# A change to a kernel

A Trainium2 kernel in Tile for eight cores. Each change is traced through the code before it is run; then its result is given, and at the end why.

## The inputs

From the reference program:

~~~python
kernel_name = 'mk_adj_preln_d2_adj_512_3d8471'
def setup_float32(seed: int = 0):
    np.random.seed(seed)
    _w = jnp.asarray
    def _rec_inputs():
        import jax
        import jax.numpy as jnp
        _gk = jax.random.key(0)
        x = -0.0003929 + 0.9999 * jax.random.normal(jax.random.fold_in(_gk, 1), (64, 256, 512), jnp.float32)
        _a = jax.random.bernoulli(jax.random.fold_in(_gk, 2), 0.0625, (256, 256))
        _a = jnp.logical_or(_a, jnp.swapaxes(_a, -1, -2))
        _a = jnp.logical_or(_a, jnp.eye(256, dtype=bool))
        _af = _a.astype(jnp.float32)
        _af = _af * jax.random.uniform(jax.random.fold_in(_gk, 3), (256, 256), jnp.float32, 0.05, 1)
        adj = _af
        return x, adj
    x, adj = _rec_inputs()
    def _L0_gnn_setup():
        import jax, jax.numpy as jnp
        import numpy as np
        B, N, D, O = (8, 4096, 512, 512)
        key = jax.random.key(0)
        k1, k2, k3, k4 = jax.random.split(key, 4)
        x = jax.random.normal(k1, (B, N, D), dtype=jnp.float32)
        adj = jax.random.uniform(k2, (N, N), dtype=jnp.float32)
        weight = jax.random.normal(k3, (D, O), dtype=jnp.float32) * 0.02
        bias = jax.random.normal(k4, (O,), dtype=jnp.float32) * 0.02
        return {'x': x, 'adj': adj, 'weight': weight, 'bias': bias}
    _L0_gnn_all = _L0_gnn_setup()
    _L0_gnn_in = {k: v for k, v in _L0_gnn_all.items() if k in ('weight', 'bias', )}
    del _L0_gnn_all
    def _L1_gnn_setup():
        import jax, jax.numpy as jnp
        import numpy as np
        B, N, D, H = (4, 2048, 512, 8)
        HD = D // H
        key = jax.random.key(0)
        ks = jax.random.split(key, 10)
        x = jax.random.normal(ks[0], (B, N, D), dtype=jnp.float32)
        adj = (jax.random.uniform(ks[1], (N, N)) < 0.1).astype(jnp.float32)
        s = 1.0 / np.sqrt(D)
        Wq = jax.random.normal(ks[2], (D, D), dtype=jnp.float32) * s
        Wk = jax.random.normal(ks[3], (D, D), dtype=jnp.float32) * s
        Wv = jax.random.normal(ks[4], (D, D), dtype=jnp.float32) * s
        Wo = jax.random.normal(ks[5], (D, D), dtype=jnp.float32) * s
        bq = jnp.zeros((D,), jnp.float32)
        bk = jnp.zeros((D,), jnp.float32)
        bv = jnp.zeros((D,), jnp.float32)
        bo = jnp.zeros((D,), jnp.float32)
        return {'x': x, 'adj': adj, 'Wq': Wq, 'bq': bq, 'Wk': Wk, 'bk': bk, 'Wv': Wv, 'bv': bv, 'Wo': Wo, 'bo': bo}
    _L1_gnn_all = _L1_gnn_setup()
    _L1_gnn_in = {k: v for k, v in _L1_gnn_all.items() if k in ('Wq', 'bq', 'Wk', 'bk', 'Wv', 'bv', 'Wo', 'bo', )}
    del _L1_gnn_all
    return {
        "x": x,
        "adj": adj,
        "L0_gnn_weight": _L0_gnn_in["weight"],
        "L0_gnn_bias": _L0_gnn_in["bias"],
        "L1_gnn_Wq": _L1_gnn_in["Wq"],
        "L1_gnn_bq": _L1_gnn_in["bq"],
        "L1_gnn_Wk": _L1_gnn_in["Wk"],
        "L1_gnn_bk": _L1_gnn_in["bk"],
        "L1_gnn_Wv": _L1_gnn_in["Wv"],
        "L1_gnn_bv": _L1_gnn_in["bv"],
        "L1_gnn_Wo": _L1_gnn_in["Wo"],
        "L1_gnn_bo": _L1_gnn_in["bo"],
    }
def setup_inputs():
    return {k: jnp.asarray(v).astype(jnp.bfloat16) for k, v in setup_float32(0).items()}
~~~

## The kernel

This version passes the check below.

~~~python
from functools import partial
from concourse import mybir
from concourse.libnrt import PhysicalAddress, get_dma_mask_from_physical, logical_to_physical_core_id
from concourse.masks import make_identity
BF = mybir.dt.bfloat16
F32 = mybir.dt.float32
ALU = mybir.AluOpType
ACTF = mybir.ActivationFunctionType
EPS = 1e-5
NB = 8
LO, HI = 1e-30, 1e30
def input_shard_spec():
    return {"x": (("core_a", "core_b", "hbm"), None, None)}
class K:
    pass
PE, ACT, DVE, POOL = "pe", "act", "dve", "pool"
LAT = {PE: 0.22, ACT: 0.17, DVE: 0.13, POOL: 0.13}
class Buf:
    def __init__(self, tag):
        self.tag, self.ops, self.tile = tag, [], None
class Op:
    def __init__(self, eng, dur, fn, deps, allocs, batch, rel, alts):
        self.eng, self.dur, self.fn, self.deps, self.allocs, self.batch, self.rel = eng, dur, fn, deps, allocs, batch, rel
        self.alts = [(eng, dur, fn)] + list(alts)
        while hasattr(fn, "func"):
            fn = fn.func
        self.kind, self.wait = fn.__name__, len(deps)
        self.succ, self.height, self.start, self.end = [], 0.0, None, None
class Graph:
    def __init__(self, depth):
        self.ops, self.depth, self.filler = [], depth, None
    def op(self, eng, dur, fn, deps=(), allocs=(), uses=(), batch=0, rel=0.0, alts=()):
        o = Op(eng, dur, fn, [d for d in deps if d], list(allocs), batch, rel, alts)
        for d in o.deps:
            d.succ.append(o)
        for a in list(allocs) + list(uses):
            a.ops.append(o)
        self.ops.append(o)
        return o
    def order(self, offset, bias):
        for o in reversed(self.ops):
            o.height = o.dur + LAT[o.eng] + max((n.height for n in o.succ), default=0.0)
        for o in self.ops:
            o.key = offset[max(o.batch, 0)] - o.height + bias.get(o.kind, 0.0)
        free = {PE: 0.0, ACT: 0.0, DVE: 0.0, POOL: 0.0}
        turns, todo, out = {}, [o for o in self.ops if not o.wait], []
        while todo:
            cand = []
            for o in todo:
                least, blocked = o.rel, False
                for a in o.allocs:
                    t = turns.setdefault(a.tag, [])
                    n = self.depth[a.tag]
                    if len(t) >= n:
                        for u in t[len(t) - n].ops:
                            if u.end is None:
                                blocked = True
                                break
                            least = max(least, u.end + LAT[u.eng])
                    if blocked:
                        break
                if blocked:
                    continue
                best = None
                for eng, dur, fn in o.alts:
                    est = max([free[eng], least] + [d.end + (LAT[d.eng] if d.eng != eng else 0.06) for d in o.deps])
                    if best is None or est + dur < best[0] + best[2] - 0.1:
                        best = (est, eng, dur, fn)
                cand.append((best, o))
            first = min(c[0][0] for c in cand)
            way, o = min((c for c in cand if c[0][0] <= first + 0.05), key=lambda c: c[1].key)
            est, o.eng, o.dur, o.fn = way
            gap = est - free[PE]
            if o.eng == PE and self.filler and gap > 0.45:
                a = Buf("pA")
                t = turns.setdefault("pA", [])
                least = max([free[PE], 0.8] + [u.end + LAT[u.eng] for u in t[-self.depth["pA"]].ops if u.end is not None] if len(t) >= self.depth["pA"] else [free[PE], 0.8])
                clear = len(t) < self.depth["pA"] or all(u.end is not None for u in t[-self.depth["pA"]].ops)
                n = int((est - 0.1 - least) / 0.14)
                if clear and n > 0:
                    f = Op(PE, n * 0.14, partial(self.filler, n), [], [a], 0, 0.0, [])
                    f.start, f.end = least, least + n * 0.14
                    a.ops.append(f)
                    t.append(a)
                    out.append(f)
                    free[PE] = f.end
                    continue
            o.start, o.end = est, est + o.dur
            free[o.eng] = o.end
            for a in o.allocs:
                turns[a.tag].append(a)
            todo.remove(o)
            for n in o.succ:
                n.wait -= 1
                if not n.wait:
                    todo.append(n)
            out.append(o)
        out.sort(key=lambda o: o.start)
        return out
def loads(tc, k, ins):
    nc = tc.nc
    c = k.const
    x = ins["x"]
    def load_x(b, eng):
        k.x[b] = k.xp.tile([128, 2, 512], BF, name="xt")
        src = x[b].rearrange("(t p) d -> p t d", p=128)
        if b == 0:
            nc.sync.dma_start(out=k.x[b][:, 0], in_=src[:, 0])
            nc.scalar.dma_start(out=k.x[b][:, 1], in_=src[:, 1])
        else:
            eng.dma_start(out=k.x[b][:], in_=src)
    def weight(key, eng):
        w = c.tile([128, 4, 512], BF, name=key)
        eng.dma_start(out=w[:], in_=ins[key].rearrange("(c p) o -> p c o", p=128))
        return w
    def rowb(key, eng):
        t = c.tile([128, 512], BF, name=key + "r")
        eng.dma_start(out=t[:], in_=ins[key].rearrange("(a d) -> a d", a=1).to_broadcast([128, 512]))
        return t
    def colb(key, eng):
        t = c.tile([128, 4], BF, name=key + "c")
        with nc.allow_non_contiguous_dma("bias columns"):
            eng.dma_start(out=t[:], in_=ins[key].rearrange("(c p) -> p c", p=128))
        return t
    load_x(0, nc.sync)
    k.adj = c.tile([128, 2, 256], BF, name="adj")
    nc.scalar.dma_start(out=k.adj[:], in_=ins["adj"].rearrange("(t p) m -> p t m", p=128))
    k.W0 = weight("L0_gnn_weight", nc.scalar)
    k.b0 = rowb("L0_gnn_bias", nc.sync)
    load_x(1, nc.sync)
    k.Wq = weight("L1_gnn_Wq", nc.sync)
    k.bq = colb("L1_gnn_bq", nc.scalar)
    k.bkr = colb("L1_gnn_bk", nc.scalar)
    k.Wk = weight("L1_gnn_Wk", nc.sync)
    k.Wv = weight("L1_gnn_Wv", nc.sync)
    load_x(2, nc.sync)
    k.bv = colb("L1_gnn_bv", nc.sync)
    k.bo = rowb("L1_gnn_bo", nc.sync)
    k.Wo = weight("L1_gnn_Wo", nc.sync)
    for b in range(3, NB):
        load_x(b, nc.sync)
def setup(tc, k, g):
    nc = tc.nc
    c = k.const
    k.ident = c.tile([128, 128], BF, name="ident")
    make_identity(nc, k.ident[:])
    k.mhalf = c.tile([128, 2], F32, name="mhalf")
    nc.gpsimd.memset(k.mhalf[:], -0.5)
    k.ones = c.tile([128, 1], F32, name="ones")
    nc.gpsimd.memset(k.ones[:], 1.0)
    k.va = []
    for i in range(3):
        va = c.tile([128, 2, 8, 65], BF, name=f"va{i}")
        nc.gpsimd.memset(va[:, :, :, 64:65], 1.0)
        k.va.append(va)
    k.mean = c.tile([128, 128], BF, name="mean")
    nc.gpsimd.memset(k.mean[:], 1.0 / 128)
    zero = c.tile([128, 256], BF, name="zero")
    nc.vector.memset(zero[:], 0.0)
    def filler(n):
        ps = k.pA.tile([128, 512], F32, name="pa")
        for _ in range(n):
            nc.tensor.matmul(ps[:, 0:256], lhsT=zero[:, 0:128], rhs=zero[:], start=True, stop=True)
    g.filler = filler
    k.rc = c.tile([128, NB, 2, 8], F32, name="rca")
    k.mask = c.tile([128, 2, 256], F32, name="mask")
    k.adjT = c.tile([128, 2, 256], BF, name="adjT")
    k.ET = c.tile([128, 2, 256], BF, name="ET")
    k.bq8 = c.tile([128, 4], F32, name="bq8")
    k.bk = c.tile([128, 4], F32, name="bkf")
    k.bob = c.tile([128, 512], F32, name="bob")
    mx = c.tile([128, 2], F32, name="mmx")
    em = c.tile([128, 2, 256], BF, name="em")
    bvb = c.tile([128, 4, 128], BF, name="bvb")
    def flip(src, buf):
        def fn():
            buf.tile = k.pT.tile([128, 4, 256], BF, name="pt")
            for t in range(2):
                for m in range(2):
                    nc.tensor.transpose(buf.tile[:, m, t * 128:(t + 1) * 128], src[:, t, m * 128:(m + 1) * 128], k.ident[:])
        return fn
    b1, b2, b3 = Buf("pT"), Buf("pT"), Buf("pA")
    o = g.op(PE, 0.4, flip(k.adj, b1), allocs=[b1], batch=-2, rel=3.2)
    k.o_adjT = g.op(DVE, 0.35, lambda: nc.vector.tensor_copy(k.adjT[:], b1.tile[:, 0:2, :]), [o], uses=[b1], batch=-2)
    def mask():
        nc.vector.tensor_scalar(k.mask[:], k.adj[:], -1.0, 1.0, op0=ALU.mult, op1=ALU.add)
        nc.vector.tensor_scalar(k.mask[:], k.mask[:], -1e9, None, op0=ALU.mult)
        nc.vector.reduce_max(mx[:], k.mask[:], axis=mybir.AxisListType.X)
        nc.vector.tensor_scalar(mx[:], mx[:], -1.0, None, op0=ALU.mult)
    def expmask():
        for t in range(2):
            nc.scalar.activation(em[:, t, :], k.mask[:, t, :], ACTF.Exp, bias=mx[:, t:t + 1])
    o = g.op(DVE, 1.9, mask, rel=7.0)
    o = g.op(ACT, 2.0, expmask, [o])
    o = g.op(PE, 0.4, flip(em, b2), [o], allocs=[b2])
    k.o_ET = g.op(DVE, 0.35, lambda: nc.vector.tensor_copy(k.ET[:], b2.tile[:, 0:2, :]), [o], uses=[b2])
    def cols():
        nc.gpsimd.tensor_scalar(k.bq8[:], k.bq[:], 0.125, None, op0=ALU.mult)
        nc.gpsimd.tensor_copy(k.bk[:], k.bkr[:])
    k.o_bqk = g.op(POOL, 0.4, cols, rel=7.0)
    o = g.op(POOL, 1.0, lambda: nc.gpsimd.tensor_copy(bvb[:], k.bv[:].unsqueeze(2).to_broadcast([128, 4, 128])), rel=12.0)
    def bob():
        b3.tile = k.pA.tile([128, 512], F32, name="pa")
        for i in range(4):
            nc.tensor.matmul(b3.tile[:], lhsT=bvb[:, i, :], rhs=k.Wo[:, i, :], start=(i == 0), stop=(i == 3))
    o = g.op(PE, 1.05, bob, [o], allocs=[b3], rel=14.5)
    k.o_bob = g.op(DVE, 0.6, lambda: nc.vector.tensor_tensor(k.bob[:], b3.tile[:], k.bo[:], op=ALU.add), [o], uses=[b3])
def batch(tc, k, g, b, cc, out):
    nc = tc.nc
    V, A, P = nc.vector, nc.scalar, nc.gpsimd
    xt = k.x[b]
    arrive = [3.5, 6.5, 11.5, 15.0][b] if b < 4 else 18.0
    def op(eng, dur, fn, deps=(), allocs=(), uses=(), rel=0.0, alts=()):
        return g.op(eng, dur, fn, deps, allocs, uses, b, rel, alts)
    def copy(eng, out, in_):
        (A.copy if eng == ACT else V.tensor_copy)(out, in_)
    def wk(tag):
        return Buf(tag)
    SH = {"hn": ([128, 2, 512], BF), "xpb": ([128, 2, 512], F32), "yT": ([128, 4, 256], BF), "x2": ([128, 2, 512], BF), "h2": ([128, 2, 512], BF), "h2T": ([128, 4, 256], BF),
          "x2b": ([128, 2, 512], F32), "qT": ([128, 4, 256], BF), "kT": ([128, 4, 256], BF), "PT": ([128, 8, 2, 256], BF), "on": ([128, 2, 512], BF), "oT": ([128, 4, 256], BF), "res": ([128, 2, 512], BF)}
    def new(buf):
        if buf.tag == "pA":
            buf.tile = k.pA.tile([128, 512], F32, name="pa")
        elif buf.tag == "pT":
            buf.tile = k.pT.tile([128, 4, 256], BF, name="pt")
        elif buf.tag == "pS":
            buf.tile = k.pS.tile([128, 2, 2, 256], F32, name="ps")
        else:
            buf.tile = k.pools[buf.tag].tile(*SH[buf.tag], name=buf.tag)
        return buf.tile
    def layernorm(which, src, dst, deps, uses, rel=0.0):
        w = {}
        def stats(t):
            def fn():
                w["st", t] = k.sm.tile([128, 6], F32, name="st")
                w["mv", t] = k.sm.tile([128, 2], F32, name="mv")
                V.bn_stats(w["st", t][:], src()[:, t, :])
                V.bn_aggr(w["mv", t][:], w["st", t][:])
            return fn
        def root(t):
            def fn():
                rs = w["rs", t] = k.sm.tile([128, 1], F32, name="rs")
                P.tensor_scalar(rs[:], w["mv", t][:, 1:2], EPS, None, op0=ALU.add)
                P.tensor_tensor(rs[:], rs[:], k.mhalf[:, 0:1], op=ALU.pow)
            return fn
        def apply(t):
            def fn():
                if t == 0:
                    new(dst)
                d = dst.tile[:, t, :]
                V.tensor_scalar(d, src()[:, t, :], w["mv", t][:, 0:1], w["rs", t][:], op0=ALU.subtract, op1=ALU.mult)
                V.tensor_scalar(d, d, 0.0, None, op0=ALU.max)
            return fn
        done = []
        for t in range(2):
            fns = [stats(t), root(t), apply(t)]
            for f, n in zip(fns, ("stats", "root", "apply")):
                f.__name__ = n + which
            o = op(DVE, 0.75, fns[0], [deps[t]], uses=uses, rel=rel)
            o = op(POOL, 0.95, fns[1], [o])
            done.append(op(DVE, 0.6, fns[2], [o] + done, allocs=[dst] if t == 0 else [], uses=uses + ([dst] if t else [])))
        return done
    hn, xpb, yT, x2, h2, h2T, x2b = (wk(n) for n in ("hn", "xpb", "yT", "x2", "h2", "h2T", "x2b"))
    o_hn = layernorm("1", lambda: xt, hn, [None, None], [], arrive)
    def f_xpb(t):
        def fn():
            if t == 0:
                new(xpb)
            P.tensor_tensor(xpb.tile[:, t, :], xt[:, t, :], k.b0[:], op=ALU.add)
        return fn
    early = b < EARLY
    if early:
        o_xpb = [None, None]
    else:
        o = op(POOL, 1.03, f_xpb(0), rel=arrive + 1, allocs=[xpb])
        o_xpb = [o, op(POOL, 1.03, f_xpb(1), [o], rel=arrive + 1, uses=[xpb])]
    o_yT = []
    for h in range(2):
        ps = Buf("pA")
        def f_adj(h=h, ps=ps):
            new(ps)
            for c2 in range(2):
                c = h * 2 + c2
                for m in range(2):
                    nc.tensor.matmul(ps.tile[:, c2 * 256:(c2 + 1) * 256], lhsT=hn.tile[:, m, c * 128:(c + 1) * 128], rhs=k.adjT[:, m, :], start=(m == 0), stop=(m == 1))
        def f_yT(eng, h=h, ps=ps):
            if h == 0:
                new(yT)
            copy(eng, yT.tile[:, 2 * h:2 * h + 2, :], ps.tile[:].rearrange("p (a b) -> p a b", a=2))
        o = op(PE, 0.53, f_adj, o_hn + [k.o_adjT], [ps], [hn])
        o_yT.append(op(ACT, 0.5, partial(f_yT, ACT), [o] + o_yT, [yT] if h == 0 else [], [ps] + ([yT] if h else []), alts=[(DVE, 0.62, partial(f_yT, DVE))]))
    o_x2, o_x2b = [], []
    for t in range(2):
        ps = Buf("pA")
        def f_lin(t=t, ps=ps):
            new(ps)
            if early:
                nc.tensor.matmul(ps.tile[:], lhsT=k.mean[:], rhs=k.b0[:], start=True, stop=False)
            for c in range(4):
                nc.tensor.matmul(ps.tile[:], lhsT=yT.tile[:, c, t * 128:(t + 1) * 128], rhs=k.W0[:, c, :], start=(c == 0 and not early), stop=(c == 3))
        def f_x2(t=t, ps=ps):
            if t == 0:
                new(x2)
            V.tensor_tensor(x2.tile[:, t, :], ps.tile[:], (xt if early else xpb.tile)[:, t, :], op=ALU.add)
        o = op(PE, 1.32 if early else 1.05, f_lin, o_yT, [ps], [yT], rel=6.5)
        o_x2.append(op(DVE, 0.6, f_x2, [o, o_xpb[t]] + o_x2, [x2] if t == 0 else [], [ps] + ([] if early else [xpb]) + ([x2] if t else [])))
    o_h2 = layernorm("2", lambda: x2.tile, h2, o_x2, [x2])
    for t in range(2):
        def f_x2b(t=t):
            if t == 0:
                new(x2b)
            P.tensor_tensor(x2b.tile[:, t, :], x2.tile[:, t, :], k.bob[:], op=ALU.add)
        o_x2b.append(op(POOL, 1.03, f_x2b, [o_x2[t], k.o_bob] + o_x2b, [x2b] if t == 0 else [], [x2] + ([x2b] if t else [])))
    def transposed(src, dst, deps):
        pt, done, prev = Buf("pT"), [], None
        for t in range(2):
            def f_tr(t=t):
                if t == 0:
                    new(pt)
                for c in range(4):
                    nc.tensor.transpose(pt.tile[:, c, t * 128:(t + 1) * 128], src.tile[:, t, c * 128:(c + 1) * 128], k.ident[:])
            def f_cp(eng, t=t):
                if t == 0:
                    new(dst)
                s = slice(t * 128, (t + 1) * 128)
                copy(eng, dst.tile[:, :, s], pt.tile[:, :, s])
            prev = op(PE, 0.29, f_tr, deps[t] + [prev], [pt] if t == 0 else [], [src] + ([pt] if t else []))
            done.append(op(DVE, 0.35, partial(f_cp, DVE), [prev] + done, [dst] if t == 0 else [], [pt] + ([dst] if t else []), alts=[(ACT, 0.5, partial(f_cp, ACT))]))
        return done
    o_h2T = transposed(h2, h2T, [[o_h2[0]], [o_h2[1]]])
    qT, kT, va = wk("qT"), wk("kT"), wk("va")
    o_q, o_k = [], []
    for ee in range(2):
        for dst, W, bias, scale, done, rel in ((qT, k.Wq, k.bq8, 0.125, o_q, 9.0), (kT, k.Wk, k.bk, 1.0, o_k, 10.5)):
            ps = Buf("pA")
            def f_qk(ee=ee, W=W, ps=ps):
                new(ps)
                for e2 in range(2):
                    e = ee * 2 + e2
                    for c in range(4):
                        nc.tensor.matmul(ps.tile[:, e2 * 256:(e2 + 1) * 256], lhsT=W[:, c, e * 128:(e + 1) * 128], rhs=h2T.tile[:, c, :], start=(c == 0), stop=(c == 3))
            def f_ev(eng, ee=ee, dst=dst, bias=bias, scale=scale, ps=ps):
                if ee == 0:
                    new(dst)
                for e2 in range(2):
                    e = ee * 2 + e2
                    src = ps.tile[:, e2 * 256:(e2 + 1) * 256]
                    if eng == ACT:
                        A.activation(dst.tile[:, e, :], src, ACTF.Identity, bias=bias[:, e:e + 1], scale=scale)
                    else:
                        V.tensor_scalar(dst.tile[:, e, :], src, scale, bias[:, e:e + 1], op0=ALU.mult, op1=ALU.add)
            o = op(PE, 1.05, f_qk, o_h2T, [ps], [h2T], rel=rel)
            done.append(op(ACT, 0.74, partial(f_ev, ACT), [o, k.o_bqk] + done, [dst] if ee == 0 else [], [ps] + ([dst] if ee else []), alts=[(DVE, 0.82, partial(f_ev, DVE))]))
    o_v = []
    for t in range(2):
        ps = Buf("pA")
        def f_v(t=t, ps=ps):
            new(ps)
            for c in range(4):
                nc.tensor.matmul(ps.tile[:], lhsT=h2T.tile[:, c, t * 128:(t + 1) * 128], rhs=k.Wv[:, c, :], start=(c == 0), stop=(c == 3))
        def f_ve(eng, t=t, ps=ps):
            copy(eng, k.va[b % 3][:, t, :, 0:64], ps.tile[:].rearrange("p (h d) -> p h d", h=8))
        o = op(PE, 1.05, f_v, o_h2T, [ps], [h2T], rel=12.0)
        o_v.append(op(ACT, 0.5, partial(f_ve, ACT), [o] + o_v, [va] if t == 0 else [], [ps] + ([va] if t else []), alts=[(DVE, 0.62, partial(f_ve, DVE))]))
    PT, on, oT, res = (wk(n) for n in ("PT", "on", "oT", "res"))
    o_P = {}
    parts = [slice(0, 128), slice(128, 256)] if b == NB - 1 else [slice(0, 256)]
    last = None
    for part in parts:
        for hp in range(4):
            ps = Buf("pS")
            n = part.stop - part.start
            def f_S(hp=hp, ps=ps, part=part, n=n):
                new(ps)
                for m in range(2):
                    for par in range(2):
                        r = slice(par * 64, par * 64 + 64)
                        nc.tensor.matmul(ps.tile[:, par, m, 0:n], lhsT=kT.tile[r, hp, m * 128:(m + 1) * 128], rhs=qT.tile[r, hp, part], start=True, stop=True)
            def f_exp(hp=hp, ps=ps, part=part, n=n, alloc=last is None):
                if alloc:
                    new(PT)
                A.activation(PT.tile[:, 2 * hp:2 * hp + 2, :, part], ps.tile[:, :, :, 0:n], ACTF.Exp)
            def f_mul(hp=hp, part=part, n=n):
                if n == 256:
                    p = PT.tile[:, 2 * hp:2 * hp + 2].rearrange("p h m q -> p h (m q)")
                    V.tensor_tensor(p, p, k.ET[:].rearrange("p m q -> p (m q)").unsqueeze(1).to_broadcast([128, 2, 512]), op=ALU.mult)
                else:
                    p = PT.tile[:, 2 * hp:2 * hp + 2, :, part]
                    V.tensor_tensor(p, p, k.ET[:, :, part].unsqueeze(1).to_broadcast([128, 2, 2, n]), op=ALU.mult)
            o = op(PE, 0.2 + 0.3 * n / 256, f_S, [o_q[hp // 2], o_k[hp // 2]], [ps], [qT, kT])
            last = op(ACT, 0.09 + 0.83 * n / 256, f_exp, [o, last], [PT] if last is None else [], [ps] + ([PT] if last else []))
            m = op(DVE, 0.08 + 0.54 * n / 256, f_mul, [last, k.o_ET], uses=[PT])
            for t in range(2):
                if part.start <= 128 * t < part.stop:
                    o_P[hp, t] = m
    rc = k.rc[:, b]
    o_on = {}
    first = None
    for t in range(2):
        for gg in range(2):
            po = Buf("pA")
            def f_AV(gg=gg, t=t, po=po):
                new(po)
                for j in range(4):
                    for m in range(2):
                        nc.tensor.matmul(po.tile[:, 65 * j:65 * j + 65], lhsT=PT.tile[:, 4 * gg + j, m, t * 128:(t + 1) * 128], rhs=k.va[b % 3][:, m, 4 * gg + j, :], start=(m == 0), stop=(m == 1))
            def f_on(gg=gg, t=t, po=po, alloc=first is None):
                if alloc:
                    new(on)
                r = rc[:, t, 4 * gg:4 * gg + 4]
                o4 = po.tile[:, 0:260].rearrange("p (h d) -> p h d", h=4)
                V.reciprocal(r, o4[:, :, 64])
                V.tensor_tensor(on.tile[:, t, 256 * gg:256 * gg + 256].rearrange("p (h d) -> p h d", h=4), o4[:, :, 0:64], r.unsqueeze(2).to_broadcast([128, 4, 64]), op=ALU.mult)
            o = op(PE, 0.3, f_AV, [o_P[2 * gg, t], o_P[2 * gg + 1, t]] + o_v, [po], [PT, va])
            o_on[t, gg] = op(DVE, 0.5, f_on, [o, first], [on] if first is None else [], [po] + ([on] if first else []))
            first = first or o_on[t, gg]
    o_oT = transposed(on, oT, [[o_on[t, 0], o_on[t, 1]] for t in range(2)])
    o_r = []
    for t in range(2):
        ps = Buf("pA")
        def f_wo(t=t, ps=ps):
            new(ps)
            for c in range(4):
                nc.tensor.matmul(ps.tile[:], lhsT=oT.tile[:, c, t * 128:(t + 1) * 128], rhs=k.Wo[:, c, :], start=(c == 0), stop=(c == 3))
        def f_res(t=t, ps=ps):
            if t == 0:
                new(res)
            V.tensor_tensor(res.tile[:, t, :], ps.tile[:], x2b.tile[:, t, :], op=ALU.add)
        o = op(PE, 1.05, f_wo, [o_oT[t]], [ps], [oT])
        o_r.append(op(DVE, 0.62, f_res, [o, o_x2b[t]] + o_r, [res] if t == 0 else [], [ps, x2b] + ([res] if t else [])))
    op(POOL, 0.6, lambda: deliver(tc, k, cc, b, res.tile, out), o_r, uses=[res])
def layernorm_relu(tc, k, src, dst):
    nc = tc.nc
    st = k.sm.tile([128, 2, 6], F32, name="st")
    mv = k.sm.tile([128, 2, 2], F32, name="mv")
    rs = k.sm.tile([128, 2], F32, name="rs")
    for t in range(2):
        nc.vector.bn_stats(st[:, t, :], src[:, t, :])
        nc.vector.bn_aggr(mv[:, t, :], st[:, t, :])
    nc.gpsimd.tensor_scalar(rs[:], mv[:, :, 1], EPS, None, op0=ALU.add)
    nc.gpsimd.tensor_tensor(rs[:], rs[:], k.mhalf[:], op=ALU.pow)
    for t in range(2):
        nc.vector.tensor_scalar(dst[:, t, :], src[:, t, :], mv[:, t, 0:1], rs[:, t:t + 1], op0=ALU.subtract, op1=ALU.mult)
    nc.vector.tensor_scalar(dst[:], dst[:], 0.0, None, op0=ALU.max)
def phase1(tc, k, b):
    nc = tc.nc
    xt = k.x[b]
    hn = k.wk.tile([128, 2, 512], BF, name="hn")
    layernorm_relu(tc, k, xt, hn)
    xpb = k.wk.tile([128, 2, 512], F32, name="xpb")
    nc.gpsimd.tensor_tensor(xpb[:], xt[:], k.b0[:].unsqueeze(1).to_broadcast([128, 2, 512]), op=ALU.add)
    yT = k.wk.tile([128, 4, 256], BF, name="yT")
    for cc in range(2):
        ps = k.pA.tile([128, 512], F32, name="pa")
        for c2 in range(2):
            c = cc * 2 + c2
            for m in range(2):
                nc.tensor.matmul(ps[:, c2 * 256:(c2 + 1) * 256], lhsT=hn[:, m, c * 128:(c + 1) * 128], rhs=k.adjT[:, m, :], start=(m == 0), stop=(m == 1))
        nc.scalar.copy(yT[:, 2 * cc:2 * cc + 2, :], ps[:].rearrange("p (a b) -> p a b", a=2))
    x2 = k.wk.tile([128, 2, 512], BF, name="x2")
    for t in range(2):
        ps = k.pA.tile([128, 512], F32, name="pa")
        for c in range(4):
            nc.tensor.matmul(ps[:], lhsT=yT[:, c, t * 128:(t + 1) * 128], rhs=k.W0[:, c, :], start=(c == 0), stop=(c == 3))
        nc.vector.tensor_tensor(x2[:, t, :], ps[:], xpb[:, t, :], op=ALU.add)
    h2 = k.wk.tile([128, 2, 512], BF, name="h2")
    layernorm_relu(tc, k, x2, h2)
    k.x2b[b] = k.wk.tile([128, 2, 512], F32, name="x2b")
    nc.gpsimd.tensor_tensor(k.x2b[b][:], x2[:], k.bob[:].unsqueeze(1).to_broadcast([128, 2, 512]), op=ALU.add)
    h2T = k.wk.tile([128, 4, 256], BF, name="h2T")
    pt = k.pT.tile([128, 4, 256], BF, name="pt")
    for t in range(2):
        for c in range(4):
            nc.tensor.transpose(pt[:, c, t * 128:(t + 1) * 128], h2[:, t, c * 128:(c + 1) * 128], k.ident[:])
    nc.scalar.copy(h2T[:], pt[:])
    qT = k.wk.tile([128, 4, 256], BF, name="qT")
    kT = k.wk.tile([128, 4, 256], BF, name="kT")
    for dst, W, bias, scale in ((qT, k.Wq, k.bq8, 0.125), (kT, k.Wk, k.bk, 1.0)):
        for ee in range(2):
            ps = k.pA.tile([128, 512], F32, name="pa")
            for e2 in range(2):
                e = ee * 2 + e2
                for c in range(4):
                    nc.tensor.matmul(ps[:, e2 * 256:(e2 + 1) * 256], lhsT=W[:, c, e * 128:(e + 1) * 128], rhs=h2T[:, c, :], start=(c == 0), stop=(c == 3))
            for e2 in range(2):
                e = ee * 2 + e2
                nc.scalar.activation(dst[:, e, :], ps[:, e2 * 256:(e2 + 1) * 256], ACTF.Identity, bias=bias[:, e:e + 1], scale=scale)
    va = k.va[b % 2]
    for t in range(2):
        ps = k.pA.tile([128, 512], F32, name="pa")
        for c in range(4):
            nc.tensor.matmul(ps[:], lhsT=h2T[:, c, t * 128:(t + 1) * 128], rhs=k.Wv[:, c, :], start=(c == 0), stop=(c == 3))
        nc.scalar.copy(va[:, t, :, 0:64], ps[:].rearrange("p (h d) -> p h d", h=8))
    k.qT[b], k.kT[b] = qT, kT
def probs_safe(tc, k, b, PT):
    nc = tc.nc
    qT, kT = k.qT[b], k.kT[b]
    for t in range(2):
        for g in range(2):
            ps = k.pS.tile([128, 2, 2, 256], F32, name="ps")
            for j in range(2):
                for par in range(2):
                    r = slice(par * 64, par * 64 + 64)
                    nc.tensor.matmul(ps[:, par, j, :], lhsT=qT[r, 2 * g + j, t * 128:(t + 1) * 128], rhs=kT[r, 2 * g + j, :], start=True, stop=True)
            mx = k.sm.tile([128, 4], F32, name="mx")
            nm = k.sm.tile([128, 4], F32, name="nm")
            sc = k.wk.tile([128, 4, 256], F32, name="sc")
            P = k.wk.tile([128, 4, 256], BF, name="P")
            for h in range(4):
                nc.vector.tensor_tensor_reduce(out=sc[:, h, :], in0=ps[:, h % 2, h // 2, :], in1=k.mask[:, t, :], scale=1.0, scalar=-3.0e38, op0=ALU.add, op1=ALU.max, accum_out=mx[:, h:h + 1])
            nc.vector.tensor_scalar(nm[:], mx[:], -1.0, None, op0=ALU.mult)
            for h in range(4):
                nc.scalar.activation(P[:, h, :], sc[:, h, :], ACTF.Exp, bias=nm[:, h:h + 1])
            pt = k.pT.tile([128, 4, 2, 128], BF, name="pt")
            for h in range(4):
                for m in range(2):
                    nc.tensor.transpose(pt[:, h, m, :], P[:, h, m * 128:(m + 1) * 128], k.ident[:])
            nc.vector.tensor_copy(PT[:, 4 * g:4 * g + 4, :, t * 128:(t + 1) * 128], pt[:])
def phase2(tc, k, b):
    nc = tc.nc
    PT = k.wk.tile([128, 8, 2, 256], BF, name="PT")
    probs_safe(tc, k, b, PT)
    va = k.va[b % 2]
    on = k.wk.tile([128, 2, 512], BF, name="on")
    rc = k.sm.tile([128, 2, 8], F32, name="rc")
    for t in range(2):
        for g in range(2):
            pa = k.pA.tile([128, 512], F32, name="pa")
            po = pa[:, 0:260].rearrange("p (h d) -> p h d", h=4)
            for j in range(4):
                for m in range(2):
                    nc.tensor.matmul(po[:, j, :], lhsT=PT[:, 4 * g + j, m, t * 128:(t + 1) * 128], rhs=va[:, m, 4 * g + j, :], start=(m == 0), stop=(m == 1))
            r = rc[:, t, 4 * g:4 * g + 4]
            nc.vector.reciprocal(r, po[:, :, 64])
            nc.vector.tensor_tensor(on[:, t, 256 * g:256 * g + 256].rearrange("p (h d) -> p h d", h=4), po[:, :, 0:64], r.unsqueeze(2).to_broadcast([128, 4, 64]), op=ALU.mult)
    oT = k.wk.tile([128, 4, 256], BF, name="oT")
    pt = k.pT.tile([128, 4, 256], BF, name="pt")
    for t in range(2):
        for c in range(4):
            nc.tensor.transpose(pt[:, c, t * 128:(t + 1) * 128], on[:, t, c * 128:(c + 1) * 128], k.ident[:])
    nc.scalar.copy(oT[:], pt[:])
    res = k.rp.tile([128, 2, 512], BF, name="res")
    for t in range(2):
        ps = k.pA.tile([128, 512], F32, name="pa")
        for c in range(4):
            nc.tensor.matmul(ps[:], lhsT=oT[:, c, t * 128:(t + 1) * 128], rhs=k.Wo[:, c, :], start=(c == 0), stop=(c == 3))
        nc.vector.tensor_tensor(res[:, t, :], ps[:], k.x2b[b][:, t, :], op=ALU.add)
    return res
def place(arm):
    rank = arm.logical % 8
    base = arm.logical - rank
    root = PhysicalAddress.from_phys(logical_to_physical_core_id(base))
    return rank, base, root, lambda r: get_dma_mask_from_physical(logical_to_physical_core_id(base + r), root.phys)
def guard(tc, k, cc):
    nc = tc.nc
    rc = k.rc[:].rearrange("p b t h -> p (b t h)")
    ok = k.const.tile([128, NB * 16], F32, name="ok")
    mn = k.const.tile([128, 1], F32, name="mn")
    nc.vector.tensor_scalar(ok[:], rc, HI, None, op0=ALU.is_le)
    nc.vector.scalar_tensor_tensor(ok[:], rc, LO, ok[:], op0=ALU.is_ge, op1=ALU.mult)
    nc.vector.tensor_reduce(mn[:], ok[:], op=ALU.min, axis=mybir.AxisListType.X)
    flag = k.const.tile([128, 1], F32, name="flag")
    nc.vector.tensor_copy(flag[:], mn[:])
    cc.remote_dma_broadcast_einops(k.flags[:], flag[:], remote_sem=cc.sems[NB + 1], repeat="R p f -> S p R f")
    cc.wait_inc(cc.sems[NB + 1], 16, acquire=[k.flags[:]])
    al = k.const.tile([128, 1], F32, name="al")
    nc.vector.tensor_reduce(al[:], k.flags[:].rearrange("p r f -> p (r f)"), op=ALU.min, axis=mybir.AxisListType.X)
    ps = k.pA.tile([128, 512], F32, name="pa")
    nc.tensor.matmul(ps[0:1, 0:1], lhsT=al[:], rhs=k.ones[:], start=True, stop=True)
    cnt = k.const.tile([1, 1], mybir.dt.int32, name="cnt")
    nc.vector.tensor_copy(cnt[:], ps[0:1, 0:1])
    return nc.values_load(cnt[0:1, 0:1], min_val=0, max_val=128)
def redo(tc, k, cc, out):
    nc = tc.nc
    E = mybir.EngineType
    for b in range(NB):
        phase1(tc, k, b)
        res = phase2(tc, k, b)
        for arm in tc.SwitchCoreId([E.Pool, E.SP], n=128):
            rank, base, root, mask = place(arm)
            if rank == 0:
                nc.sync.dma_start(out=out[b].rearrange("(t p) d -> p t d", p=128), in_=res[:])
            else:
                cc.remote_dma(k.again[rank - 1, b].rearrange("(t p) d -> p t d", p=128), res[:], remote_sem=cc.sems[NB + 2], pid=root.pnc, routing_id=root.rid, dma_engine_mask=mask(rank))
    for arm in tc.SwitchCoreId([E.Pool, E.SP], n=128):
        rank, base, root, mask = place(arm)
        if rank == 0:
            cc.wait_inc(cc.sems[NB + 2], NB * sum(mask(r).bit_count() for r in range(1, 8)), acquire=[k.again[:]])
            nc.sync.dma_start(
                out=out[NB:8 * NB].rearrange("(r b) n d -> r (b n d)", b=NB).rearrange("r (p e) -> p r e", p=128),
                in_=k.again[:].rearrange("r b n d -> r (b n d)").rearrange("r (p e) -> p r e", p=128))
def deliver(tc, k, cc, b, res, out):
    nc = tc.nc
    E = mybir.EngineType
    parts = [(b, slice(0, 2))] if b < NB - 1 else [(b, slice(0, 1)), (b + 1, slice(1, 2))]
    for arm in tc.SwitchCoreId([E.Pool, E.SP, E.Activation] if b == NB - 1 else [E.Pool, E.SP], n=128):
        rank, base, root, mask = place(arm)
        inc = sum(mask(r).bit_count() for r in range(1, 8))
        if rank == 0 and b == 0:
            cc.wait_entry_barrier(synchronizes=[k.slots[0][:]])
        for sem, T in parts:
            rows = slice(T.start * 128, T.stop * 128)
            if rank == 0:
                (nc.sync if b < NB - 1 else nc.scalar).dma_start(out=out[b, rows].rearrange("(t p) d -> p t d", p=128), in_=res[:, T])
                cc.wait_inc(cc.sems[sem], inc, acquire=[k.slots[sem][:]])
                nc.sync.dma_start(
                    out=out.rearrange("(r b) n d -> b r n d", b=NB)[b, 1:8, rows].rearrange("r n d -> r (n d)").rearrange("r (p e) -> p r e", p=128),
                    in_=k.slots[sem].rearrange("r n d -> r (n d)").rearrange("r (p e) -> p r e", p=128))
            else:
                cc.remote_dma(k.slots[sem][rank - 1].rearrange("(t p) d -> p t d", p=128), res[:, T], remote_sem=cc.sems[sem], pid=root.pnc, routing_id=root.rid, dma_engine_mask=mask(rank))
EARLY = 2
BIAS = {'<lambda>': 4.95, 'f_cp': 11.57, 'f_x2b': -12.81, 'stats2': -5.84, 'f_yT': 13.09, 'f_qk': 2.01, 'expmask': -4.39, 'fn': 2.55, 'root2': -2.2, 'f_on': -10.59, 'f_wo': 3.91, 'mask': -4.11, 'f_x2': 7.73, 'f_exp': -4.82, 'root1': 2.08, 'f_S': -8.97, 'f_ev': 15.63, 'f_tr': -2.59, 'apply1': -1.99, 'f_ve': 6.61, 'f_v': 5.58, 'f_res': 4.02, 'f_lin': 13.67, 'f_adj': -0.81, 'cols': -7.25, 'apply2': -2.04, 'f_mul': 1.86, 'f_AV': 4.19, 'bob': 3.58, 'stats1': -1.42}
OFFSET = [0, 9.34, 20.2, 27.44, 42.53, 74.53, 81.04, 91.19]
DEPTH = {"hn": 3, "xpb": 3, "yT": 2, "x2": 2, "h2": 2, "h2T": 2, "x2b": 3, "qT": 2, "kT": 2, "PT": 2, "on": 2, "oT": 2, "res": 3, "va": 3, "pA": 5, "pT": 1, "pS": 1}
def kernel(tc, ins, outs):
    nc = tc.nc
    out = outs[0]
    k = K()
    k.x, k.x2b, k.qT, k.kT = {}, {}, {}, {}
    from contextlib import ExitStack
    with ExitStack() as es:
        k.const = es.enter_context(tc.tile_pool(name="const", bufs=1))
        k.xp = es.enter_context(tc.tile_pool(name="xp", bufs=NB))
        k.sm = es.enter_context(tc.tile_pool(name="sm", bufs=6))
        k.wk = es.enter_context(tc.tile_pool(name="wk", bufs=2))
        k.rp = es.enter_context(tc.tile_pool(name="rp", bufs=3))
        k.pools = {n: (k.rp if d == 3 else k.wk) for n, d in DEPTH.items()}
        for n in ("pA", "pT", "pS"):
            setattr(k, n, es.enter_context(tc.psum_pool(name=n, bufs=DEPTH[n])))
        k.slots = [nc.dram_tensor(f"slots{b}", [7, 256 if b < NB - 1 else 128, 512], BF) for b in range(NB + 1)]
        k.again = nc.dram_tensor("again", [7, NB, 256, 512], BF)
        k.flags = k.const.tile([128, 8, 1], F32, name="flags")
        with tc.collective(replica_groups=[list(range(8))], shared_outs=[s[:] for s in k.slots] + [k.again[:], k.flags[:]], sems=NB + 3) as cc:
            g = Graph(DEPTH)
            with tc.manual_schedule():
                loads(tc, k, ins)
                setup(tc, k, g)
                for b in range(NB):
                    batch(tc, k, g, b, cc, out)
                for o in g.order(OFFSET, BIAS):
                    o.fn()
            good = guard(tc, k, cc)
            with tc.If(good < 128):
                redo(tc, k, cc, out)
~~~

## The check

Each version is built for the chip and then run in the instruction-level simulator with its race detector on. The run must end, and the outputs must be finite and agree with the reference within bounds. A version can fail by a data race, a semaphore race, a deadlock, NaN or inf, wrong values, a read of memory that it has not written, or a refusal by the build. The simulator fills memory that was never written with NaN and refuses most reads of bytes that still belong to an earlier tile. Tile gives a tile its slot at its first write; tiles of one tag take their slots in the order in which the code first writes them, while other ready work may be reordered; a deadlock over slots is found when the kernel is built.

## Change 1, to the kernel above

~~~diff
--- before.py
+++ after.py
@@ -181,19 +181,25 @@
         return fn
     b1, b2, b3 = Buf("pT"), Buf("pT"), Buf("pA")
     o = g.op(PE, 0.4, flip(k.adj, b1), allocs=[b1], batch=-2, rel=3.2)
-    k.o_adjT = g.op(DVE, 0.35, lambda: nc.vector.tensor_copy(k.adjT[:], b1.tile[:, 0:2, :]), [o], uses=[b1], batch=-2)
+    def f_adjT(eng):
+        (nc.scalar.copy if eng == ACT else nc.vector.tensor_copy)(k.adjT[:], b1.tile[:, 0:2, :])
+    k.o_adjT = g.op(DVE, 0.35, partial(f_adjT, DVE), [o], uses=[b1], batch=-2, alts=[(ACT, 0.5, partial(f_adjT, ACT))])
     def mask():
-        nc.vector.tensor_scalar(k.mask[:], k.adj[:], -1.0, 1.0, op0=ALU.mult, op1=ALU.add)
-        nc.vector.tensor_scalar(k.mask[:], k.mask[:], -1e9, None, op0=ALU.mult)
+        nc.scalar.activation(k.mask[:], k.adj[:], ACTF.Identity, bias=k.ones[:], scale=-1.0)
+        nc.scalar.activation(k.mask[:], k.mask[:], ACTF.Copy, scale=-1e9)
+    def maskmax():
         nc.vector.reduce_max(mx[:], k.mask[:], axis=mybir.AxisListType.X)
         nc.vector.tensor_scalar(mx[:], mx[:], -1.0, None, op0=ALU.mult)
     def expmask():
         for t in range(2):
             nc.scalar.activation(em[:, t, :], k.mask[:, t, :], ACTF.Exp, bias=mx[:, t:t + 1])
-    o = g.op(DVE, 1.9, mask, rel=7.0)
-    o = g.op(ACT, 2.0, expmask, [o])
-    o = g.op(PE, 0.4, flip(em, b2), [o], allocs=[b2])
-    k.o_ET = g.op(DVE, 0.35, lambda: nc.vector.tensor_copy(k.ET[:], b2.tile[:, 0:2, :]), [o], uses=[b2])
+    def f_ET(eng):
+        (nc.scalar.copy if eng == ACT else nc.vector.tensor_copy)(k.ET[:], b2.tile[:, 0:2, :])
+    o = g.op(ACT, 1.2, mask, rel=3.4)
+    o = g.op(DVE, 0.8, maskmax, [o])
+    o = g.op(ACT, 1.0, expmask, [o])
+    o = g.op(PE, 0.3, flip(em, b2), [o], allocs=[b2])
+    k.o_ET = g.op(DVE, 0.35, partial(f_ET, DVE), [o], uses=[b2], alts=[(ACT, 0.5, partial(f_ET, ACT))])
     def cols():
         nc.gpsimd.tensor_scalar(k.bq8[:], k.bq[:], 0.125, None, op0=ALU.mult)
         nc.gpsimd.tensor_copy(k.bk[:], k.bkr[:])
@@ -230,6 +236,7 @@
         return buf.tile
     def layernorm(which, src, dst, deps, uses, rel=0.0):
         w = {}
+        either = b < EITHER
         def stats(t):
             def fn():
                 w["st", t] = k.sm.tile([128, 6], F32, name="st")
@@ -242,23 +249,29 @@
                 rs = w["rs", t] = k.sm.tile([128, 1], F32, name="rs")
                 P.tensor_scalar(rs[:], w["mv", t][:, 1:2], EPS, None, op0=ALU.add)
                 P.tensor_tensor(rs[:], rs[:], k.mhalf[:, 0:1], op=ALU.pow)
+                if either:
+                    nb = w["nb", t] = k.sm.tile([128, 1], F32, name="nb")
+                    P.tensor_scalar(nb[:], w["mv", t][:, 0:1], rs[:], -1.0, op0=ALU.mult, op1=ALU.mult)
             return fn
-        def apply(t):
+        def apply(t, eng):
             def fn():
                 if t == 0:
                     new(dst)
                 d = dst.tile[:, t, :]
+                if eng == ACT:
+                    A.activation(d, src()[:, t, :], ACTF.Relu, bias=w["nb", t][:], scale=w["rs", t][:])
+                    return
                 V.tensor_scalar(d, src()[:, t, :], w["mv", t][:, 0:1], w["rs", t][:], op0=ALU.subtract, op1=ALU.mult)
                 V.tensor_scalar(d, d, 0.0, None, op0=ALU.max)
             return fn
         done = []
         for t in range(2):
-            fns = [stats(t), root(t), apply(t)]
+            fns = [stats(t), root(t), apply(t, DVE)]
             for f, n in zip(fns, ("stats", "root", "apply")):
                 f.__name__ = n + which
             o = op(DVE, 0.75, fns[0], [deps[t]], uses=uses, rel=rel)
-            o = op(POOL, 0.95, fns[1], [o])
-            done.append(op(DVE, 0.6, fns[2], [o] + done, allocs=[dst] if t == 0 else [], uses=uses + ([dst] if t else [])))
+            o = op(POOL, 1.2 if either else 0.95, fns[1], [o])
+            done.append(op(DVE, 0.6, fns[2], [o] + done, allocs=[dst] if t == 0 else [], uses=uses + ([dst] if t else []), alts=[(ACT, 0.75, apply(t, ACT))] if either else []))
         return done
     hn, xpb, yT, x2, h2, h2T, x2b = (wk(n) for n in ("hn", "xpb", "yT", "x2", "h2", "h2T", "x2b"))
     o_hn = layernorm("1", lambda: xt, hn, [None, None], [], arrive)
@@ -387,7 +400,7 @@
                 else:
                     p = PT.tile[:, 2 * hp:2 * hp + 2, :, part]
                     V.tensor_tensor(p, p, k.ET[:, :, part].unsqueeze(1).to_broadcast([128, 2, 2, n]), op=ALU.mult)
-            o = op(PE, 0.2 + 0.3 * n / 256, f_S, [o_q[hp // 2], o_k[hp // 2]], [ps], [qT, kT])
+            o = op(PE, 0.16 + 0.27 * n / 256, f_S, [o_q[hp // 2], o_k[hp // 2]], [ps], [qT, kT])
             last = op(ACT, 0.09 + 0.83 * n / 256, f_exp, [o, last], [PT] if last is None else [], [ps] + ([PT] if last else []))
             m = op(DVE, 0.08 + 0.54 * n / 256, f_mul, [last, k.o_ET], uses=[PT])
             for t in range(2):
@@ -411,7 +424,7 @@
                 o4 = po.tile[:, 0:260].rearrange("p (h d) -> p h d", h=4)
                 V.reciprocal(r, o4[:, :, 64])
                 V.tensor_tensor(on.tile[:, t, 256 * gg:256 * gg + 256].rearrange("p (h d) -> p h d", h=4), o4[:, :, 0:64], r.unsqueeze(2).to_broadcast([128, 4, 64]), op=ALU.mult)
-            o = op(PE, 0.3, f_AV, [o_P[2 * gg, t], o_P[2 * gg + 1, t]] + o_v, [po], [PT, va])
+            o = op(PE, 0.26, f_AV, [o_P[2 * gg, t], o_P[2 * gg + 1, t]] + o_v, [po], [PT, va])
             o_on[t, gg] = op(DVE, 0.5, f_on, [o, first], [on] if first is None else [], [po] + ([on] if first else []))
             first = first or o_on[t, gg]
     o_oT = transposed(on, oT, [[o_on[t, 0], o_on[t, 1]] for t in range(2)])
@@ -609,8 +622,9 @@
             else:
                 cc.remote_dma(k.slots[sem][rank - 1].rearrange("(t p) d -> p t d", p=128), res[:, T], remote_sem=cc.sems[sem], pid=root.pnc, routing_id=root.rid, dma_engine_mask=mask(rank))
 EARLY = 2
-BIAS = {'<lambda>': 4.95, 'f_cp': 11.57, 'f_x2b': -12.81, 'stats2': -5.84, 'f_yT': 13.09, 'f_qk': 2.01, 'expmask': -4.39, 'fn': 2.55, 'root2': -2.2, 'f_on': -10.59, 'f_wo': 3.91, 'mask': -4.11, 'f_x2': 7.73, 'f_exp': -4.82, 'root1': 2.08, 'f_S': -8.97, 'f_ev': 15.63, 'f_tr': -2.59, 'apply1': -1.99, 'f_ve': 6.61, 'f_v': 5.58, 'f_res': 4.02, 'f_lin': 13.67, 'f_adj': -0.81, 'cols': -7.25, 'apply2': -2.04, 'f_mul': 1.86, 'f_AV': 4.19, 'bob': 3.58, 'stats1': -1.42}
-OFFSET = [0, 9.34, 20.2, 27.44, 42.53, 74.53, 81.04, 91.19]
+EITHER = 3
+BIAS = {}
+OFFSET = [8.0 * b for b in range(NB)]
 DEPTH = {"hn": 3, "xpb": 3, "yT": 2, "x2": 2, "h2": 2, "h2T": 2, "x2b": 3, "qT": 2, "kT": 2, "PT": 2, "on": 2, "oT": 2, "res": 3, "va": 3, "pA": 5, "pT": 1, "pS": 1}
 def kernel(tc, ins, outs):
     nc = tc.nc
~~~

### Trace

1. The diff, hunk by hunk.
   - `setup`: the adjT copy may go to ACT. The mask arithmetic moves from DVE to two ACT activations, released at 3.4 instead of 7.0. `maskmax` becomes its own DVE op. The ET copy may go to ACT. Tags pT and pA are as before.
   - `layernorm`: `either = b < EITHER`. `root` also writes a new `sm` tile `nb` [128,1] F32. `apply` gains an engine argument with an ACT Relu form.
   - `f_S` and `f_AV`: duration estimates only.
   - Constants: `EITHER = 3`, `BIAS = {}`, `OFFSET = [8.0 * b ...]`. The emission order of every op changes.

2. ACT mask. `nc.scalar.activation(k.mask[:], k.adj[:], ACTF.Identity, bias=k.ones[:], scale=-1.0)` gives 1 - adj, and the Copy with scale -1e9 gives -1e9(1 - adj). The Trainium skill states that an activation computes func(scale * in + bias), with a per-partition pointer or an immediate, so the algebra equals the old `tensor_scalar` pair. `k.ones` is [128,1] F32 and is filled by `nc.gpsimd.memset(k.ones[:], 1.0)` at the top of `setup`, which is traced before `g.order` emits anything. `k.adj` is loaded before that. Tile derives both waits from the accesses.

3. Does `k.mask` still reach every reader complete? The order is `mask` (ACT), `maskmax` (DVE, writes `mx`), `expmask` (ACT, bias `mx`), `flip(em, b2)` (PE). Each has the previous `o` as dependency. `redo` also reads `k.mask`, later, under the same name. In-place Copy over `k.mask` uses one engine and an identical pattern, and Tile tracks the same-engine RAW. Closed.

4. `f_adjT` and `f_ET`: `partial(f_adjT, ACT)` copies PSUM to SBUF. ScalarE may read PSUM at any dtype, and the output is bf16 in SBUF. `fn.__name__` is reached through `fn.func`. The chosen form arrives through `est, o.eng, o.dur, o.fn = way`. Buffer b1 has `uses=[b1]`, so pT's next turn waits for that op's end.

5. `nb`. `P.tensor_scalar(nb[:], w["mv", t][:, 0:1], rs[:], -1.0, op0=ALU.mult, op1=ALU.mult)` gives -mean*rs. All operands are SBUF F32, so GpSimd touches no PSUM. `rs` is the pointer scalar, just written by the same engine, and Tile orders that dependency. ACT then forms relu(x*rs - mean*rs), equal to the old two-step value up to fp32 rounding before bf16. Finite and within ordinary tolerance.

6. ACT apply and allocation. With t = 0 either form calls `new(dst)` first, and t = 1 depends on `done`. If t = 0 goes to DVE and t = 1 to ACT, both write disjoint halves of one tile. `stats`, `root` and `apply` of one t share `w`, and `w["nb", t]` exists whenever the alternative is offered, since both depend on `either`. For b = 0, 1, 2 it holds; for b = 3..7 `alts` is empty. Closed.

7. Emission against tracked slots. A candidate needs every op of the tile `n` turns back to have `u.end` set, and `least` is at or above that end. After `out.sort(key=lambda o: o.start)` the old tile's users are therefore emitted before the new tile's first write. This holds for any `OFFSET` and `BIAS`. DEPTH matches the pools: 3 maps to `rp` with 3, 2 to `wk` with 2, and pA 5, pT 1, pS 1. PSUM: 5 + 1 + 2 = 8 banks.

8. Untracked tiles: `sm` tags st, mv, rs, nb with 6 slots each do not appear in `allocs`. Could a seventh `mv` be written on DVE before the first `apply` on DVE? That would be a cycle, as DVE would wait for a slot that its own later instruction releases. `stats1` has no alloc, so in a DVE gap it runs ahead.
   - First trips: arrivals 3.5, 6.5, 11.5, 15.0. Batch 0 stats end near 5.0 and its applies near 7; two in flight. Batches 1 and 2 follow alike, with hn depth 3 free.
   - Middle: batches 4 to 7 all release at 18, eight stats. hn for batch 4 needs `f_adj` of batch 1 (near 11), and batch 5 needs that of batch 2 (near 15), so those applies follow their roots. Batches 6 and 7 wait for `f_adj` of 3 and 4, which can be late: four `mv` held.
   - On top, `stats2` of one batch holds two: 4 + 2 = 6, the limit. Two batches of `stats2` at once would exceed it.

9. What spaces those out? Keys are 8b - height. An `apply1` of batch b outranks `stats1` of batch b + 1 by several units, and `apply2` of batch 2 outranks both. `apply2` needs h2, depth 2, freed by transposes, so a `stats2` pair normally clears in about 2 to 3 units, and successive `f_lin` pairs on a loaded PE come further apart. The count stays at about six by this estimate, without an exact run of the list scheduler. It is not proved.

10. `nb` slots: at most 12 tiles, batches 0 to 2, retired with their applies, so no more are live than `mv`. Deadlock there needs the same pile-up. Last trips: by batch 7 only stats2 tiles are live.

11. `deliver`: res is tracked and the semaphores are by batch, with per-sender slots, so none of it changes. Later batches start with offsets 8 apart, so batch 0 delivers first, and its entry-barrier wait precedes the others on Pool.

12. Forecast. The new operands are legal and written before being read. The tracked tiles are safe under any order, `k.va[b % 3]` only if `va` is taken in batch order. The riskiest access is the first write of `mv` in `stats` under the new order, with six slots and no turn bookkeeping; the `apply1` key ahead of later `stats1`, with hn free for batches 4 and 5, is the line that keeps the estimated count at six. A slot deadlock at build is the main alternative. A pass is slightly likelier.

Verdict before the run: it passes the check (chance of passing: 60 in 100).

### Result

The version deadlocked.

~~~text
concourse.bass_interp.DeadlockException: Deadlock detected!
Tile mv_558 (needed by I-560, InstBNStatsAggregate from kernel.py::245) is waiting for a slot of tag 'mv' (without tag= or offset=, a tile's tag is its name) of pool 'sm' (bufs=6); all of that tag's slots are held by mv_466, mv_481, mv_502, mv_519, mv_535, mv_547.
If the tiles on a line above must be live at the same time, raise bufs= for their tag or give some of them another tag.
Core 0, ins I-572, InstTensorScalarPtr from kernel.py::264 deadlocked waiting for instruction I-560, InstBNStatsAggregate from kernel.py::245 to start in instruction I-572
Core 0, ins I-573, InstTensorScalarPtr from kernel.py::265 deadlocked waiting for instruction I-572, InstTensorScalarPtr from kernel.py::264 to complete in instruction I-573
Core 0, ins I-577, InstTensorTensor from kernel.py::399 deadlocked waiting for instruction I-573, InstTensorScalarPtr from kernel.py::265 to start in instruction I-577
Core 0, ins I-584, InstTensorScalarPtr from kernel.py::264 deadlocked waiting for instruction I-577, InstTensorTensor from kernel.py::399 to start in instruction I-584
Core 0, ins I-585, InstTensorScalarPtr from kernel.py::265 deadlocked waiting for instruction I-584, InstTensorScalarPtr from kernel.py::264 to complete in instruction I-585
Core 0, ins I-600, InstTensorCopy from kernel.py::222 deadlocked waiting for instruction I-585, InstTensorScalarPtr from kernel.py::265 to start in instruction I-600
Core 0, ins I-603, InstBNStats from kernel.py::244 deadlocked waiting for instruction I-600, InstTensorCopy from kernel.py::222 to start in instruction I-603
Core 0, ins I-604, InstBNStatsAggregate from kernel.py::245 deadlocked waiting for instruction I-603, InstBNStats from kernel.py::244 to complete in instruction I-604
Core 0, ins I-604, InstBNStatsAggregate from kernel.py::245 deadlocked waiting for instruction I-560, InstBNStatsAggregate from kernel.py::245 to start in instruction I-604
[cut]
~~~

## Trying a fix

Step 8 found it: mv_558, needed by I-560 of `stats`, is the seventh `mv` over `bufs=6`, and I-572 of `apply` follows I-560 in DVE order. Pool `sm` needs slots for any order; `bufs=32` also covers `st`, `rs` and `nb`.

~~~diff
--- before.py
+++ after.py
@@ -636,5 +636,5 @@
         k.const = es.enter_context(tc.tile_pool(name="const", bufs=1))
         k.xp = es.enter_context(tc.tile_pool(name="xp", bufs=NB))
-        k.sm = es.enter_context(tc.tile_pool(name="sm", bufs=6))
+        k.sm = es.enter_context(tc.tile_pool(name="sm", bufs=32))
         k.wk = es.enter_context(tc.tile_pool(name="wk", bufs=2))
         k.rp = es.enter_context(tc.tile_pool(name="rp", bufs=3))
~~~

Eight batches with two layernorms of two halves write 32 `mv` tiles, so none waits under any emission order; `redo` starts later. The pool grows to about 9 KiB per partition, and the estimated SBUF total is near 185 KiB of about 208. What remains is a second fault hidden by the first: a first write of a tracked tile out of turn, or `k.va[b % 3]` taken out of batch order. Both look unlikely. Chance of passing: 84 in 100.

The patched version passed the check.

The run confirms that the pool's depth was the fault; the patched version was not run on a chip. It cures the fault: the first order writes 32 `mv` tiles, so none waits for a slot. Nothing of the change is undone, and only SBUF space is given up. `st`, `rs` and `nb` share the pool and are covered. The SBUF total in the forecast is an estimate; the run shows only that the build accepts it.

## Why change 1 failed

All six `mv` slots were held when I-560 needed a seventh, and the `apply` I-572 stands behind I-560 on DVE. The printed lines do not say which held tile I-572 reads; that such a later `apply` is what frees a slot is read from the code. A tag whose tiles `Graph.order` does not count is sure of its slots under any emission order when it has as many as its dependencies let live at once. The rule comes from the message and from the check's account of first writes. Before the change the same six slots and uncounted tiles passed only because of the order then emitted. The code's own bound is 16, two `mv` tiles for each of the eight batches: `stats2` of a batch follows both of its `apply1` ops through `f_adj`, `f_yT`, `f_lin` and `f_x2`, so the `mv` tiles of its two layernorms are never live together.

On a chip. The build stops while the instructions are being ordered, so no program exists and nothing reaches a chip.

The trace in hindsight. Step 8 found the mechanism and counted "4 + 2 = 6, the limit". Step 9 then dismissed it: "An `apply1` of batch b outranks `stats1` of batch b + 1". Rank does not decide there. `order` drops a blocked op with `continue`, and compares keys only among candidates within `first + 0.05`, so a `stats` that can start now beats an `apply` still waiting for its root. That selection line, with the missing `allocs`, shows that the scheduler does not cap `mv` at six.

Step 9's "a `stats2` pair normally clears in about 2 to 3 units" was an estimate that counted no queueing on Pool, where `root`, lengthened to 1.2 for batches 0 to 2, shares the engine with `f_xpb` and `f_x2b`. Step 12 repeated the rank as the closing line. The times in step 8 at which `stats`, `apply` and `f_adj` finish were not run either; the arrivals and the release at 18 are constants of the code.

Step 7 holds, but only for tags in `DEPTH`. Step 10's count of 12 `nb` tiles is right, and the 32 slots of the patched version cover it. Its "no more are live than `mv`" does not follow: where `apply` goes to ACT, `root` is the last reader of `mv`, while `nb` is held until that `apply`. Its "by batch 7 only stats2 tiles are live" is not shown either: `stats1` of batch 7 writes two `mv` tiles that live until its `apply1` ops.

To carry over. When a change rewrites the priorities of a list scheduler, bound the live tiles of every tag the scheduler does not count by dependencies and depths, not by rank. If that bound exceeds `bufs` and the freeing op can come later on the same in-order engine, a slot deadlock is possible.
